# A change to a kernel

A Trainium2 kernel in raw Bass. Each change is traced through the code before it is run; then its result is given, and at the end why.

## The inputs

From the reference program:

~~~python
kernel_name = 'mk_decoder_postln_d1_seqx_r8_0f99c6'
~~~

The reference program's inputs, by name, type and shape:

~~~text
x: float32 [64, 64, 128]
ctx_1024: float32 [64, 64, 128]
L0_attn_W_dtw: float32 [64, 128]
L0_attn_W_dt: float32 [128, 64]
L0_attn_b_dt: float32 [128]
L0_attn_A_log: float32 [128, 16]
L0_attn_W_B: float32 [16, 128]
L0_attn_W_C: float32 [16, 128]
L0_attn_Dp: float32 [128]
L0_attn_ln_g: float32 [128]
L0_attn_ln_b: float32 [128]
L0_attn_W_out: float32 [128, 128]
L0_xattn_igate_kernel: float32 [384, 4]
L0_xattn_igate_bias: float32 [4]
L0_xattn_fgate_kernel: float32 [384, 4]
L0_xattn_fgate_bias: float32 [4]
L0_xattn_outnorm_scale: float32 [128]
L0_ffn_gate_w: float32 [128, 8]
L0_ffn_w1: float32 [8, 128, 512]
L0_ffn_w3: float32 [8, 128, 512]
L0_ffn_w2: float32 [8, 512, 128]
~~~

## The kernel

This version passes the check below. Parts that the changes do not touch are left out, as marked.

~~~python
import concourse.bass as bass
from concourse import mybir
from contextlib import ExitStack
def decoder_layer(nc, x_tok, x_T, ctx_tok, ctx_T, W_dtw_T, W_dt_T, b_dt, A_log, W_BC_T, Dp, ln_g, ln_b, W_out_T,
                  gate_kernel, gate_bias, outnorm, router_w, w1, w3, w2, out):
    f32, bf16, i32 = mybir.dt.float32, mybir.dt.bfloat16, mybir.dt.int32
    ALU, ACT, AX = mybir.AluOpType, mybir.ActivationFunctionType, mybir.AxisListType
    ds = bass.ds
    P = 128
    D, T = x_T.shape
    S = 64
    N = A_log.shape[1]
    R = W_dtw_T.shape[1]
    CH = 512
    NCH = T // CH
    TB = CH // P
    H = 4
    NT = T // P
    BIG = 1.0e30
    ctx = ExitStack()
    with ctx:
        def sb(name, shape, dt=f32):
            return ctx.enter_context(nc.sbuf_tensor(name, shape, dt))
        def pb(name, shape):
            return ctx.enter_context(nc.psum_tensor(name, shape, f32))
        def sem(name):
            return ctx.enter_context(nc.semaphore(name))
# ... lines 28 to 40 left out
        ident = sb("ident", [P, P])
# ... lines 42 to 48 left out
        eps5 = sb("eps5", [P, 1])
        PAD = CH
        xT = sb("xT", [D, T])
        dx = sb("dx", [D, T + PAD])
        decay = sb("decay", [D, T + PAD])
# ... lines 54 to 59 left out
        c_sb = sb("c_sb", [D, 2, CH])
        hc = sb("hc", [D, 2, CH])
# ... lines 62 to 66 left out
        st = sb("st", [P, TB, 6])
        mv = sb("mv", [P, TB, 2])
        lv = sb("lv", [P, TB])
        rstd = sb("rstd", [P, TB])
        st2 = sb("st2", [P, TB, 6])
        mv2 = sb("mv2", [P, TB, 2])
        lv2 = sb("lv2", [P, TB])
# ... lines 74 to 77 left out
        x1_all = sb("x1_all", [P, NCH + 1, TB, D])
        x1T_all = sb("x1T_all", [D, T + PAD])
# ... lines 80 to 107 left out
        sq = sb("sq", [P, TB * H, S // 2])
        flat3 = lambda v: v[:].rearrange("p a b -> p (a b)")
        pabs, pexp, plog, prel = flat3(hv), flat3(cen), flat3(sq), flat3(x1c)
# ... lines 111 to 137 stand in the diff
        pC = pb("pC", [P, 2, CH])
        py = pb("py", [P, CH])
        pq = pb("pq", [P, CH])
        ld_w, ld_x, ld_g = sem("ld_w"), sem("ld_x"), sem("ld_g")
        s_memset, s_const, s_const2 = sem("s_memset"), sem("s_const"), sem("s_const2")
        s_setup_pe, s_proj, s_aexp = sem("s_setup_pe"), sem("s_proj"), sem("s_aexp")
        s_A = sem("s_A")
        s_dtp, s_dts, s_pre, s_bcp = sem("s_dtp"), sem("s_dts"), sem("s_pre"), sem("s_bcp")
        s_abs, s_ex, s_log, s_rel, s_dl, s_dx, s_dec = (sem("s_abs"), sem("s_ex"), sem("s_log"), sem("s_rel"),
                                                        sem("s_dl"), sem("s_dx"), sem("s_dec"))
        s_b1, s_b2, s_b3, s_b4 = sem("s_b1"), sem("s_b2"), sem("s_b3"), sem("s_b4")
        B_ready, C_ready, a_ready, C_copied = sem("B_ready"), sem("C_ready"), sem("a_ready"), sem("C_copied")
        u_done, h_done, hc_done, y_acc = sem("u_done"), sem("h_done"), sem("hc_done"), sem("y_acc")
        y_copied, p_done, p_copied, st_done = sem("y_copied"), sem("p_done"), sem("p_copied"), sem("st_done")
        mv_done, lv_done, rs_done, z_done = sem("mv_done"), sem("lv_done"), sem("rs_done"), sem("z_done")
        xc_done = sem("xc_done")
        st2_done, mv2_done, lv2_done, rs2_done, x1_done = (sem("st2_done"), sem("mv2_done"), sem("lv2_done"),
                                                           sem("rs2_done"), sem("x1_done"))
        x1T_done, x1T_copied, g_done, g_copied = sem("x1T_done"), sem("x1T_copied"), sem("g_done"), sem("g_copied")
        ld_chunk, ld_ctx, x1_kept, x1T_kept = sem("ld_chunk"), sem("ld_ctx"), sem("x1_kept"), sem("x1T_kept")
        s_reset = sem("s_reset")
        s_bc = sem("s_bc")
        s_out = sem("s_out")
# ... lines 161 to 166 stand in the diff
        qk_done, lm1, lm2, D_done, C_done, av_done = (sem("qk_done"), sem("lm1"), sem("lm2"), sem("D_done"),
                                                      sem("C_done"), sem("av_done"))
        n_step, cen_done, sq_done, vsum_done, vlog_done, vrs_done = (sem("n_step"), sem("cen_done"), sem("sq_done"),
                                                                     sem("vsum_done"), sem("vlog_done"), sem("vrs_done"))
        sc_done, zb_done, mvb_done, lvb_done, rsb_done, x2_done = (sem("sc_done"), sem("zb_done"), sem("mvb_done"),
                                                                   sem("lvb_done"), sem("rsb_done"), sem("x2_done"))
# ... lines 173 to 186 stand in the diff
        @block.sync
# ... lines 188 to 193 stand in the diff
                             (gbias[:], gate_bias.broadcast_to([P, 2 * H]))):
                sp.dma_start(dst, src).then_inc(ld_w, 16)
            sp.dma_start(xT[:, :], x_T).then_inc(ld_x, 16)
            sp.dma_start(xbuf[:], x_blocks[:, 0]).then_inc(ld_chunk, 16)
            sp.dma_start(cT_st[:], ctx_T[:, 0:CH]).then_inc(ld_ctx, 16)
            sp.dma_start(onorm[:], outnorm.broadcast_to([P, D])).then_inc(ld_f, 16)
            sp.dma_start(rw[:], router_w).then_inc(ld_f, 16)
            sp.dma_start(w3_sb[:], w3.rearrange("e d f -> d e f")).then_inc(ld_f, 16)
# ... lines 202 to 224 left out
            with sp.Fori(0, NCH) as c:
# ... lines 226 to 228 left out
                sp.dma_start(x1Tc[:], x1T_all[:, ds(c * CH + CH, CH)]).then_inc(b_x1, 16)
                sp.dma_start(cTc[:], ctx_T[:, ds(c * CH, CH)]).then_inc(b_x1, 16)
                for j in range(2):
                    sp.dma_start(hc[:].rearrange("p a (m s) -> p (a m) s", s=S)[64 * j:64 * j + 64],
                                 m_v[j, ds(c, 1)].broadcast_to([64, TB * H, S])
                                 ).then_inc(b_mb, 16)
                for b in range(TB):
                    sp.dma_start(V1[:, H * b:H * b + H, 0:S // 2],
# ... lines 237 to 253 stand in the diff
            nc.gpsimd.memset(sel[:], 0.0).then_inc(s_memset, 1)
            nc.gpsimd.memset(eps5[:], 1e-5).then_inc(s_const, 1)
            pool.wait_ge(s_memset, 2)
            nc.gpsimd.affine_select(out=ident[:], in_=ident[:], compare_op=ALU.not_equal, fill=1.0, base=0,
                                    pattern=[[-1, P]], channel_multiplier=1).then_inc(s_const, 1)
            for part in range(3):
                pool.wait_ge(s_const, 2 + part)
                v = sel[2 * N * part:2 * N * (part + 1), :, :]
                nc.gpsimd.affine_select(out=v, in_=v, compare_op=ALU.not_equal, fill=1.0, base=0,
                                        pattern=[[-1, 2 * N], [0, P]], channel_multiplier=1).then_inc(s_const, 1)
# ... lines 264 to 277 left out
            with pool.Fori(0, NCH) as c:
                for n in range(N):
# ... lines 280 to 282 left out
                    pool.wait_ge(h_done, k + 1 + ONE)
                    pool.wait_ge(C_copied, k + 1)
                    pool.wait_ge(y_acc, k + 1)
                    nc.gpsimd.tensor_tensor(hc[:, n % 2], h[:, n % 2], c_sb[:, n % 2], ALU.mult).then_inc(hc_done, 1)
            residual(NCH)
            pool.wait_ge(hc_done, NCH * N + 2)
            nc.gpsimd.memset(tri[:], 1.0).then_inc(g_const, 1)
# ... lines 290 to 310 stand in the diff
                pool.wait_ge(lm2, c + ONE)
                nc.gpsimd.tensor_tensor(lmask.rearrange("p (m s) -> p m s", s=S), maskT[:].unsqueeze(1).to_broadcast(v16),
                                        mb.rearrange("p (m s) -> p m s", s=S), ALU.subtract).then_inc(lm1, 1)
                pool.wait_ge(cen_done, c + 1)
                nc.gpsimd.tensor_tensor(sq[:], cen[:], cen[:], ALU.mult).then_inc(sq_done, 1)
# ... lines 316 to 321 stand in the diff
            nc.tensor.matmul(pq[:, 0:D], center[:], gw[:], start=True, stop=True)
            nc.tensor.matmul(pq[:, D:2 * D], lnb_rep[:], wout[:], start=True, stop=True).then_inc(s_const2, 1)
            pe.wait_ge(s_proj, 1)
            pe.wait_ge(ld_x, 16)
            with pe.Fori(0, NCH) as c:
                x_c = xT[:, ds(c * CH, CH)]
                pe.wait_ge(s_dts, c + ONE)
                close_wait(pe)
# ... lines 330 to 382 left out
            with pe.Fori(0, NCH) as c:
                for n in range(N):
# ... lines 385 to 393 left out
                    if n == 0:
                        pe.wait_ge(y_copied, c + 1)
                        nc.tensor.matmul(py[:], diag_dp[:], xT[:, ds(c * CH, CH)], start=True, stop=False)
                    nc.tensor.matmul(py[:], ident[:], hc[:, n % 2], start=False, stop=(n == N - 1)).then_inc(y_acc, 1)
# ... lines 398 to 404 stand in the diff
            pe.wait_ge(gate_step, 5)
            nc.tensor.transpose(pC[:, 1, 0:P], mrow[:], ident[:]).then_inc(gate_step, 1)
            pe.wait_ge(E_ready, 1)
            HD = D // H
            with pe.Fori(0, NCH) as c:
                pe.wait_ge(b_x1, 48 * c + 48)
                pe.wait_ge(C_done, c + ONE)
# ... lines 412 to 424 left out
                for b in range(TB):
                    for j in range(2):
                        for hh in range(H):
                            m = b * H + hh
                            last = nc.tensor.matmul(pC[S * j:S * j + S, b // 2, ((b % 2) * H + hh) * (HD + 1):((b % 2) * H + hh + 1) * (HD + 1)],
                                                    Cm[S * j:S * j + S, m * S:m * S + S], V1[S * j:S * j + S, m],
                                                    start=True, stop=True)
                last.then_inc(av_done, 1)
# ... lines 433 to 470 stand in the diff
            act.wait_ge(ld_w, 16 * 11)
            nc.scalar.activation(Aneg[:], alog[:], ACT.Exp).then_inc(s_aexp, 1)
            with act.Fori(0, NCH) as c:
                act.wait_ge(s_dtp, c + 1)
                act.wait_ge(s_pre, c + ONE)
                nc.scalar.copy(dt_sb[:], pa[0:R, 0]).then_inc(s_dts, 1)
                act.wait_ge(s_rel, c + 1 + ONE)
                nc.scalar.activation(pabs, pB[:, 0], ACT.Abs, bias=bdt[:]).then_inc(s_abs, 1)
# ... lines 479 to 534 left out
            act.wait_ge(g_copied, NCH + 1 + ONE)
# ... lines 536 to 539 left out
            nc.scalar.activation(gexp[:], gabs[:], ACT.Exp, scale=-1.0).then_inc(act_step, 1)
            act.wait_ge(act_step, 2)
# ... lines 542 to 547 stand in the diff
                nc.scalar.activation(Dm, lmask, ACT.Exp).then_inc(D_done, 1)
                act.wait_ge(vsum_done, c + 1)
                nc.scalar.activation(vlog[:], vsum[:], ACT.Ln, scale=float(H) / D, bias=eps5[:]).then_inc(vlog_done, 1)
                act.wait_ge(vlog_done, c + 1)
                nc.scalar.activation(vrs[:], vlog[:], ACT.Exp, scale=-0.5).then_inc(vrs_done, 1)
                act.wait_ge(mvb_done, c + 1)
                nc.scalar.activation(lv[:], mv[:, :, 1], ACT.Ln, bias=eps5[:]).then_inc(lvb_done, 1)
# ... lines 555 to 573 stand in the diff
            dve.wait_ge(s_const, 9)
            nc.vector.memset(py[:], 0.0).then_inc(y_acc, 2)
            nc.vector.tensor_scalar(gw[:], wout[:], lng[:], None, ALU.mult)
            nc.vector.tensor_copy(lnb_rep[:], lnb[:].to_broadcast([D, P]))
            nc.vector.tensor_scalar(diag_dp[:], ident[:], dp[:], None, ALU.mult)
            nc.vector.tensor_copy(proj[:, D:2 * D], ident[:])
            nc.vector.tensor_tensor(gkv[:], gk[:, 1], gk[:, 2], ALU.add).then_inc(s_setup_pe, 1)
# ... lines 581 to 685 left out
            nc.vector.tensor_tensor(g_sb[:].rearrange(v3, h=H), gv[:, :, 0:H], pq[:, 0:NG].rearrange(v3, h=H),
                                    ALU.subtract).then_inc(gate_step, 1)
            dve.wait_ge(gate_step, 4)
            nc.vector.tensor_tensor_scan(mrow[:], fence[:], pC[:, 0, 0:P], 0.0, ALU.add, ALU.max).then_inc(gate_step, 1)
# ... lines 690 to 692 left out
            nc.vector.tensor_tensor(nlog[:], cs_sb[:], pC[:, 1, 0:NG], ALU.add).then_inc(gate_step, 1)
            dve.wait_ge(E_ready, 1)
# ... lines 695 to 700 stand in the diff
                lm = lmask.rearrange("p (m s) -> p m s", s=S)
                close_wait(dve)
                nc.vector.tensor_tensor(lm, lm, g_c, ALU.add).then_inc(lm2, 1)
                dve.wait_ge(D_done, c + 1)
                dve.wait_ge(qk_done, c + 1)
                scale = float(HD) ** -0.5
                for hh in range(H):
                    bank = (pa if hh < 2 else pB)[:, hh % 2, 0:TB * S].rearrange("p (b s) -> p b s", s=S)
# ... lines 709 to 744 left out
                for b in range(TB):
                    last = nc.vector.bn_stats(st[:, b], z[:, b])
                last.then_inc(stb_done, 1)
                dve.wait_ge(stb_done, c + 1)
                close_wait(dve)
                for b in range(TB):
                    last = nc.vector.bn_aggr(mv[:, b], st[:, b])
# ... lines 752 to 836 stand in the diff
    ("ctx_tok", lambda i: i["ctx_1024"].reshape(4096, 128)),
    ("ctx_T", lambda i: i["ctx_1024"].reshape(4096, 128).T),
    ("W_dtw_T", lambda i: i["L0_attn_W_dtw"].T),
    ("W_dt_T", lambda i: i["L0_attn_W_dt"].T),
# ... lines 841 to 875 left out
~~~

## The check

Each version is built for the chip and then run in the instruction-level simulator with its race detector on. The run must end, and the outputs must be finite and agree with the reference within bounds. A version can fail by a data race, a semaphore race, a deadlock, NaN or inf, wrong values, a read of memory that it has not written, or a refusal by the build. The simulator fills memory that was never written with NaN and refuses most reads of bytes that still belong to an earlier tile.

## Change 1, to the kernel above

~~~diff
--- before.py
+++ after.py
@@ -111,27 +111,68 @@
         delta = x1Tc[:]
         E, F = w1.shape[0], w1.shape[2]
         FB = F // P
-        x2_st = sb("x2_st", [P, TB, D])
+        K2 = 2
+        REG = T + P
+        NTIL = K2 * T // P + E
+        NTAB = NTIL + 1
+        SPARE = NTAB - K2 * T // P
+        ROW = D + 2
+        x2r = sb("x2r", [P, K2, TB, ROW])
         x2T_st = sb("x2T_st", [D, CH])
         rw = sb("rw", [D, E])
-        logits = sb("logits", [P, NCH, TB, E])
         w1_sb = decay[:, 0:E * F].rearrange("p (e f) -> p e f", e=E)
         w3_sb = sb("w3_sb", [D, E, F])
         w2_sb = x1T_all[:, 0:E * F].rearrange("p (e f d) -> p e f d", e=E, f=FB)
         rank = sb("rank", [P, E])
-        top = sb("top", [P, 2, NT])
-        tie = sb("tie", [P, NT, E])
-        tmax = sb("tmax", [P, NT])
-        hot = sb("hot", [P, 2, NT, E])
-        rest = sb("rest", [P, NT, E])
-        share = sb("share", [P, 2, NT])
-        wi = sb("wi", [P, NCH, TB, E])
+        lgc = sb("lgc", [P, TB, E])
+        top = sb("top", [P, K2, TB])
+        tie = sb("tie", [P, TB, E])
+        tmax = sb("tmax", [P, TB])
+        hot = sb("hot", [P, K2, TB, E])
+        rest = sb("rest", [P, TB, E])
+        mask = sb("mask", [P, TB, E], bf16)
+        tri_s = sb("tri_s", [P, P], bf16)
+        ones = sb("ones", [P, P], bf16)
+        share = sb("share", [P, 3, TB])
+        pos = sb("pos", [P, TB, E])
+        carry = sb("carry", [P, E])
+        hp = sb("hp", [P, K2 * TB, E])
+        posf = sb("posf", [P, K2 * TB])
+        idx = sb("idx", [P, K2 * TB], i32)
+        destf = sb("destf", [P, K2, TB])
+        regbase = sb("regbase", [P, E])
+        cnt = sb("cnt", [P, E])
+        kstep = sb("kstep", [P, E, T // P])
+        kcmp = sb("kcmp", [P, E, T // P])
+        ntl = sb("ntl", [P, E])
+        cum = sb("cum", [P, E])
+        onesf = sb("onesf", [P, E])
+        skip = sb("skip", [P, E])
+        zif = sb("zif", [P, E])
+        zidx = sb("zidx", [P, E], i32)
+        pcol = sb("pcol", [P, 1])
+        zrow = sb("zrow", [P, ROW])
+        tix = sb("tix", [P, NTAB])
+        tge = sb("tge", [P, NTAB, E])
+        tw = sb("tw", [P, NTAB, E])
+        tsum = sb("tsum", [P, 2, NTAB])
+        eoff = sb("eoff", [P, NTAB], i32)
+        rowt = sb("rowt", [P, NTAB], i32)
+        ffn = x1_all[:].rearrange("p c b d -> p (c b d)")
+        xin = ffn[:, 0:4 * D].rearrange("p (a d) -> p a d", a=4)
+        xgT = ffn[:, 512:1024].rearrange("p (a d) -> p a d", a=4)
+        hs = ffn[:, 1024:2048].rearrange("p (a f) -> p a f", a=2)
+        hT = ffn[:, 2048:3072].rearrange("p (a f) -> p a f", a=2)
+        yt = ffn[:, 3072:3584].rearrange("p (a d) -> p a d", a=4)
         sil = u
-        hT = x1_all[:].rearrange("p c b d -> p (c b d)")[:, 0:2 * FB * CH].rearrange("p (a f c) -> p a f c", a=2, f=FB)
-        acc = sb("acc", [P, TB, D])
-        zf = sb("zf", [P, TB, D])
+        meta = sb("meta", [P, 4, 2])
+        y0b, y1b, zf = h, c_sb, hc
         x2_all = xT
-        x2T_all = dx
+        w1_flat = decay[:, 0:E * F]
+        w3_flat = w3_sb[:].rearrange("p e f -> p (e f)")
+        w2_flat = x1T_all[:, 0:E * F]
+        xg_dram = nc.dram_tensor("xg_dram", (E * REG + SPARE * P, ROW), f32, kind="Internal").ap()
+        y2_dram = nc.dram_tensor("y2_dram", (K2 * T + P, D), f32, kind="Internal").ap()
         m_dram = nc.dram_tensor("m_dram", (NG, P), f32, kind="Internal").ap()
         pa = pb("pa", [P, 2, CH])
         pB = pb("pB", [P, 2, CH])
@@ -161,6 +202,16 @@
         x_blocks = x_tok.rearrange("(c b p) d -> p c b d", p=P, b=TB)
         out_blocks = out.rearrange("(c b p) d -> p c b d", p=P, b=TB)
         passed, act_step, b_free, hv_done, stb_done = sem("passed"), sem("act_step"), sem("b_free"), sem("hv_done"), sem("stb_done")
+        sc_sem, r_step, r_exp, mask_done, rk_done, x2r_done, idx_done = (sem("sc_sem"), sem("r_step"), sem("r_exp"),
+                                                                         sem("mask_done"), sem("rk_done"),
+                                                                         sem("x2r_done"), sem("idx_done"))
+        t_step, tab_done, zero_out, x_in, m_in, xT_tr, xT_cp = (sem("t_step"), sem("tab_done"), sem("zero_out"),
+                                                                [sem(f"x_in{r}") for r in range(4)], [sem(f"m_in{r}") for r in range(4)], sem("xT_tr"), sem("xT_cp"))
+        up_done, sil_done, mul_done, hT_tr, hT_cp, dn_done, y_cp, y_out = (
+            sem("up_done"), sem("sil_done"), sem("mul_done"), sem("hT_tr"), sem("hT_cp"), sem("dn_done"), sem("y_cp"),
+            [sem(f"y_out{r}") for r in range(4)])
+        y_in, zsum, fst, fmv, frs, fz, spread_rdy = ([sem(f"y_in{r}") for r in range(2)], sem("zsum"), sem("fst"), sem("fmv"), sem("frs"),
+                                                     sem("fz"), sem("spread_rdy"))
         gate_step, g_const, m_ready, m_stored, E_ready = (sem("gate_step"), sem("g_const"), sem("m_ready"),
                                                           sem("m_stored"), sem("E_ready"))
         b_x1, b_x1T, b_cT, b_v, b_mb = sem("b_x1"), sem("b_x1T"), sem("b_cT"), sem("b_v"), sem("b_mb")
@@ -173,14 +224,10 @@
         x2T_done, x2T_copied, lg_done, lg_copied, x2_kept, x2T_kept = (sem("x2T_done"), sem("x2T_copied"),
                                                                        sem("lg_done"), sem("lg_copied"),
                                                                        sem("x2_kept"), sem("x2T_kept"))
-        ld_f, r_step, r_exp, wi_ready = sem("ld_f"), sem("r_step"), sem("r_exp"), sem("wi_ready")
-        h_up, sil_done, hT_done, dn_done, acc_done = (sem("h_up"), sem("sil_done"), sem("hT_done"), sem("dn_done"),
-                                                      sem("acc_done"))
-        f_step, f_mv, f_lv, f_rs, f_z, f_out = (sem("f_step"), sem("f_mv"), sem("f_lv"), sem("f_rs"), sem("f_z"),
-                                                sem("f_out"))
+        ld_f = sem("ld_f")
         ONE = 1
-        primed = (s_dts, s_b2, s_abs, s_rel, s_pre, s_dl, z_done, g_copied, p_done, x1T_kept, x1_kept, x1T_done, h_done,
-                  b_free, lm2, C_done, hv_done, lg_copied, x2_kept, x2T_kept, hT_done, acc_done, s_out)
+        primed = (hT_cp, s_dts, s_b2, s_abs, s_rel, s_pre, s_dl, z_done, g_copied, p_done, x1T_kept, x1_kept, x1T_done, h_done,
+                  b_free, lm2, C_done, hv_done, lg_copied, x2_kept, r_exp)
         def close_wait(engine):
             engine.sem_inc(passed, 1)
         block = ctx.enter_context(nc.Block())
@@ -188,6 +235,10 @@
         def _(sp):
             for started in primed:
                 sp.sem_inc(started, ONE)
+            sp.sem_inc(mul_done, 2)
+            sp.sem_inc(dn_done, 1)
+            sp.sem_inc(y_cp, 2)
+            sp.sem_inc(xT_tr, 4)
             for dst, src in ((wdtw[:], W_dtw_T), (wdt[:], W_dt_T), (bdt[:], b_dt), (alog[:], A_log),
                              (wbc[:], W_BC_T), (dp[:], Dp), (lng[:], ln_g), (lnb[:], ln_b), (wout[:], W_out_T),
                              (gk[:], gate_kernel.rearrange("(s p) g -> p s g", p=P)),
@@ -237,17 +288,58 @@
                                  c_blocks[:, ds(c, 1), b].rearrange("p c (h e) -> p (c h) e", h=H)).then_inc(b_v, 16)
                 sp.wait_ge(x2_done, c + 1)
                 close_wait(sp)
-                sp.dma_start(x2_all[:, ds(c * CH, CH)], x2_st[:].rearrange("p b d -> p (b d)")).then_inc(x2_kept, 16)
-                sp.wait_ge(x2T_copied, c + 1)
-                close_wait(sp)
-                sp.dma_start(x2T_all[:, ds(c * CH, CH)], x2T_st[:]).then_inc(x2T_kept, 16)
+                sp.dma_start(x2_all[:, ds(c * CH, CH)].rearrange("p (b d) -> p b d", b=TB),
+                             x2r[:, 0, :, 0:D]).then_inc(x2_kept, 16)
             sp.wait_ge(b_free, NCH + ONE)
             sp.dma_start(w2_sb, w2.rearrange("e (b p) d -> p e b d", p=P)).then_inc(ld_f, 16)
-            with sp.Fori(0, NCH) as c:
-                sp.wait_ge(f_z, c + 1)
+            sp.wait_ge(tab_done, 1)
+            sp.dma_start(xg_dram[E * REG:, :].rearrange("(n p) r -> p n r", p=P),
+                         zrow[:].unsqueeze(1).to_broadcast([P, SPARE, ROW])).then_inc(zero_out, 16)
+            sp.wait_ge(zero_out, 16)
+            sp.wait_ge(sc_sem, 128 * NCH + 16 * E + 16)
+            sp.wait_ge(x2_kept, 16 * NCH + ONE)
+            def load_x(q, slot):
+                i = 4 * q + slot
+                sp.wait_ge(xT_tr, i - 3 + 4)
                 close_wait(sp)
-                sp.dma_start(out_blocks[:, ds(c, 1)].rearrange("p c b d -> p (c b) d"), zf[:]).then_inc(s_out, 16)
-            sp.wait_ge(s_out, 16 * NCH + ONE)
+                row = sp.value_load(rowt[0:1, ds(i, 1)], min_val=0, max_val=E * REG + (SPARE - 1) * P)
+                sp.dma_start(xin[:, slot % 4], xg_dram[ds(row, P), 0:D]).then_inc(x_in[slot % 4], 16)
+            def load_meta(q, slot):
+                i = 4 * q + slot
+                sp.wait_ge(y_out[slot % 4], 16 * (q + slot // 4 + 1))
+                close_wait(sp)
+                row = sp.value_load(rowt[0:1, ds(i, 1)], min_val=0, max_val=E * REG + (SPARE - 1) * P)
+                sp.dma_start(meta[:, slot % 4], xg_dram[ds(row, P), D:ROW]).then_inc(m_in[slot % 4], 16)
+            sp.wait_ge(tab_done, 2)
+            load_x(0, 0)
+            with sp.Fori(0, NTIL // 4) as it:
+                for r in range(4):
+                    i = it * 4 + r
+                    load_x(it, r + 1)
+                    load_meta(it, r)
+            for r in range(4):
+                sp.wait_ge(y_out[r], 16 * (NTIL // 4 + 1))
+            y_blocks = y2_dram[0:K2 * T].rearrange("(k c b p) d -> k p c b d", k=K2, p=P, b=TB)
+            v4 = "p (b d) -> p b d"
+            def fetch(c, slot):
+                sp.dma_start(y0b[:, slot].rearrange(v4, b=TB), y_blocks[0][:, ds(c, 1)].rearrange("p c b d -> p (c b) d")
+                             ).then_inc(y_in[slot], 16)
+                sp.dma_start(y1b[:, slot].rearrange(v4, b=TB), y_blocks[1][:, ds(c, 1)].rearrange("p c b d -> p (c b) d")
+                             ).then_inc(y_in[slot], 16)
+            def store(c, slot):
+                sp.wait_ge(fz, c + 1)
+                close_wait(sp)
+                sp.dma_start(out_blocks[:, ds(c, 1)].rearrange("p c b d -> p (c b) d"),
+                             zf[:, slot].rearrange(v4, b=TB)).then_inc(s_out, 16)
+            fetch(0, 0)
+            fetch(1, 1)
+            with sp.Fori(0, NCH // 2 - 1) as it:
+                for r in range(2):
+                    store(it * 2 + r, r)
+                    fetch(it * 2 + r + 2, r)
+            store(NCH - 2, 0)
+            store(NCH - 1, 1)
+            sp.wait_ge(s_out, 16 * NCH)
         @block.gpsimd
         def _(pool):
             nc.gpsimd.memset(ident[:], 0.0).then_inc(s_memset, 1)
@@ -290,21 +382,44 @@
             nc.gpsimd.memset(fence[:], 0.0).then_inc(g_const, 1)
             nc.gpsimd.memset(maskT[:], 0.0).then_inc(g_const, 1)
             nc.gpsimd.memset(V1[:, :, S // 2:], 1.0).then_inc(g_const, 1)
-            nc.gpsimd.memset(acc[:], 0.0).then_inc(g_const, 1)
-            pool.wait_ge(g_const, 5)
+            nc.gpsimd.memset(zrow[:, 0:D], 0.0).then_inc(g_const, 1)
+            nc.gpsimd.memset(zrow[:, D + 1:], 0.0).then_inc(g_const, 1)
+            nc.gpsimd.memset(ones[:], 1.0).then_inc(g_const, 1)
+            nc.gpsimd.memset(onesf[:], 1.0).then_inc(g_const, 1)
+            nc.gpsimd.memset(tri_s[:], 1.0).then_inc(g_const, 1)
+            pool.wait_ge(g_const, 9)
             nc.gpsimd.memset(fence[:, 0:P:S], -BIG).then_inc(g_const, 1)
-            for e in range(E):
-                nc.gpsimd.memset(rank[:, e:e + 1], float(E - e)).then_inc(g_const, 1)
+            imprecise = dict(allow_small_or_imprecise_dtypes=True)
+            nc.gpsimd.iota(rank[:], pattern=[[-1, E]], base=E, channel_multiplier=0, **imprecise).then_inc(g_const, 1)
+            nc.gpsimd.iota(regbase[:], pattern=[[REG, E]], base=0, channel_multiplier=0, **imprecise).then_inc(g_const, 1)
+            nc.gpsimd.iota(carry[:], pattern=[[REG, E]], base=0, channel_multiplier=0, **imprecise).then_inc(g_const, 1)
+            nc.gpsimd.iota(destf[:], pattern=[[T, K2], [P, TB]], base=0, channel_multiplier=1,
+                           **imprecise).then_inc(g_const, 1)
+            nc.gpsimd.iota(kstep[:], pattern=[[0, E], [P, T // P]], base=0, channel_multiplier=0,
+                           **imprecise).then_inc(g_const, 1)
+            nc.gpsimd.iota(tix[:], pattern=[[1, NTAB]], base=0, channel_multiplier=0, **imprecise).then_inc(g_const, 1)
+            nc.gpsimd.iota(pcol[:], pattern=[[0, 1]], base=0, channel_multiplier=1, **imprecise).then_inc(g_const, 1)
+            nc.gpsimd.iota(zrow[:, D:D + 1].bitcast(i32), pattern=[[0, 1]], base=K2 * T,
+                           channel_multiplier=1).then_inc(g_const, 1)
+            nc.gpsimd.affine_select(out=tri_s[:], in_=tri_s[:], compare_op=ALU.is_gt, fill=0.0, base=0,
+                                    pattern=[[1, P]], channel_multiplier=-1).then_inc(g_const, 1)
             nc.gpsimd.affine_select(out=tri[:], in_=tri[:], compare_op=ALU.is_ge, fill=0.0, base=0,
                                     pattern=[[1, P]], channel_multiplier=-1).then_inc(g_const, 1)
-            pool.wait_ge(g_const, 7 + E)
+            pool.wait_ge(g_const, 20)
             nc.gpsimd.memset(tri[0:S, S:P], 0.0).then_inc(g_const, 1)
-            pool.wait_ge(g_const, 8 + E)
+            pool.wait_ge(g_const, 21)
             for j in range(2):
                 nc.gpsimd.affine_select(out=maskT[S * j:S * j + S], in_=maskT[S * j:S * j + S], compare_op=ALU.is_ge,
                                         fill=-BIG, base=0, pattern=[[1, S]],
                                         channel_multiplier=-1).then_inc(g_const, 1)
-                pool.wait_ge(g_const, 9 + E + j)
+                pool.wait_ge(g_const, 22 + j)
+            nothing = bass.IndirectOffsetOnAxis(ap=zrow[:, D:D + 1].bitcast(i32), axis=0)
+            nc.gpsimd.indirect_dma_start(out=xg_dram, out_offset=nothing, in_=zrow[:], in_offset=None).then_inc(sc_sem, 16)
+            for ahead in range(4):
+                nc.gpsimd.indirect_dma_start(out=y2_dram, out_offset=nothing, in_=zrow[:, 0:D],
+                                             in_offset=None).then_inc(y_out[ahead], 16)
+                pool.wait_ge(y_out[ahead], 16)
+            pool.wait_ge(sc_sem, 16)
             v16 = [P, TB * H, S]
             with pool.Fori(0, NCH) as c:
                 pool.wait_ge(b_mb, 32 * c + 32)
@@ -316,6 +431,31 @@
                 pool.wait_ge(sc_done, 2 * c + 1)
                 nc.gpsimd.tensor_tensor(z[:], hv[:].rearrange("p (b h) e -> p b (h e)", b=TB), x1c[:],
                                         ALU.add).then_inc(zb_done, 1)
+                pool.wait_ge(x2r_done, 2 * c + 2)
+                pool.wait_ge(idx_done, c + 1)
+                close_wait(pool)
+                for k in range(K2):
+                    for b in range(TB):
+                        m = k * TB + b
+                        nc.gpsimd.indirect_dma_start(
+                            out=xg_dram, out_offset=bass.IndirectOffsetOnAxis(ap=idx[:, m:m + 1], axis=0),
+                            in_=x2r[:, k, b], in_offset=None).then_inc(sc_sem, 16)
+            pool.wait_ge(tab_done, 1)
+            for e in range(E):
+                nc.gpsimd.indirect_dma_start(
+                    out=xg_dram, out_offset=bass.IndirectOffsetOnAxis(ap=zidx[:, e:e + 1], axis=0),
+                    in_=zrow[:], in_offset=None).then_inc(sc_sem, 16)
+            def scatter(q, slot):
+                i = 4 * q + slot
+                pool.wait_ge(y_cp, i + 1 + 2)
+                pool.wait_ge(m_in[slot % 4], 16 * (q + slot // 4 + 1))
+                close_wait(pool)
+                nc.gpsimd.indirect_dma_start(
+                    out=y2_dram, out_offset=bass.IndirectOffsetOnAxis(ap=meta[:, slot % 4, 0:1].bitcast(i32), axis=0),
+                    in_=yt[:, slot % 4], in_offset=None).then_inc(y_out[slot % 4], 16)
+            with pool.Fori(0, NTIL // 4) as it:
+                for r in range(4):
+                    scatter(it, r)
         @block.tensor
         def _(pe):
             pe.wait_ge(s_setup_pe, 1)
@@ -398,7 +538,7 @@
             for n in range(N):
                 tail(NCH, n)
             pe.wait_ge(gate_step, 1)
-            pe.wait_ge(g_const, 10 + E)
+            pe.wait_ge(g_const, 23)
             nc.tensor.matmul(pq[:, 0:NG], tri[:], lfg[:], start=True, stop=True).then_inc(gate_step, 1)
             pe.wait_ge(gate_step, 3)
             nc.tensor.transpose(pC[:, 0, 0:P], g_sb[:], ident[:]).then_inc(gate_step, 1)
@@ -433,38 +573,82 @@
                 pe.wait_ge(x2_done, c + 1)
                 pe.wait_ge(lg_copied, c + ONE)
                 for b in range(TB):
-                    last = nc.tensor.transpose(pq[:, b * P:(b + 1) * P], x2_st[:, b], ident[:])
+                    last = nc.tensor.transpose(pq[:, b * P:(b + 1) * P], x2r[:, 0, b, 0:D], ident[:])
                 last.then_inc(x2T_done, 1)
                 pe.wait_ge(x2T_copied, c + 1)
                 for b in range(TB):
                     last = nc.tensor.matmul(py[:, b * E:(b + 1) * E], x2T_st[:, b * P:(b + 1) * P], rw[:], start=True,
                                             stop=True)
                 last.then_inc(lg_done, 1)
-            pe.wait_ge(x2T_kept, 16 * NCH + ONE)
-            pe.wait_ge(ld_f, 80)
-            pe.wait_ge(r_step, 100)
-            NU = E * FB
-            with pe.Fori(0, NCH) as c:
-                x_c = x2T_all[:, ds(c * CH, CH)]
-                def down(e):
-                    pe.wait_ge(hT_done, c * NU + (e + 1) * FB)
-                    pe.wait_ge(acc_done, c * E + e - 1 + ONE + 1)
-                    for b in range(TB):
-                        for f in range(FB):
-                            last = nc.tensor.matmul((pC, pC)[0][:, e % 2, b * D:(b + 1) * D], hT[:, e % 2, f, b * P:(b + 1) * P],
-                                                    w2_sb[:, e, f], start=(f == 0), stop=(f == FB - 1))
-                    last.then_inc(dn_done, 1)
-                for e in range(E):
-                    for f in range(FB):
-                        i = e * FB + f
-                        pe.wait_ge(hT_done, c * NU + i - 1 + ONE + 1)
-                        close_wait(pe)
-                        nc.tensor.matmul(pa[:, i % 2], w1_sb[:, e, f * P:(f + 1) * P], x_c, start=True, stop=True)
-                        nc.tensor.matmul(pB[:, i % 2], w3_sb[:, e, f * P:(f + 1) * P], x_c, start=True,
-                                         stop=True).then_inc(h_up, 1)
-                    if e > 0:
-                        down(e - 1)
-                down(E - 1)
+                pe.wait_ge(mask_done, c + 1)
+                pe.wait_ge(x2T_copied, c + 1)
+                nc.tensor.matmul(pq[:, 0:TB * E], tri_s[:], mask[:].rearrange("p b e -> p (b e)"), start=True, stop=False)
+                for b in range(TB):
+                    left = TB - 1 - b
+                    if left:
+                        nc.tensor.matmul(pq[:, (b + 1) * E:TB * E].rearrange("p (b e) -> p b e", e=E), ones[:],
+                                         mask[:, b].unsqueeze(1).to_broadcast([P, left, E]), start=False, stop=left == 1)
+                for b in range(TB):
+                    last = nc.tensor.matmul(py[:, TB * E:(TB + 1) * E], ones[:], mask[:, b], start=(b == 0),
+                                            stop=(b == TB - 1))
+                last.then_inc(rk_done, 1)
+            pe.wait_ge(ld_f, 64)
+            pe.wait_ge(tab_done, 2)
+            tiles = dict(min_val=0, max_val=(E - 1) * F)
+            def up(q, slot):
+                i = 4 * q + slot
+                pe.wait_ge(xT_cp, i + 1)
+                pe.wait_ge(mul_done, i - 1 + 2)
+                close_wait(pe)
+                eo = pe.value_load(eoff[0:1, ds(i, 1)], **tiles)
+                lhs = xgT[:, slot % 4]
+                nc.tensor.matmul(pa[:, slot % 2], lhs, w1_flat[:, ds(eo, F)], start=True, stop=True)
+                nc.tensor.matmul(pB[:, slot % 2], lhs, w3_flat[:, ds(eo, F)], start=True, stop=True).then_inc(up_done, 1)
+            def turn_h(q, slot):
+                i = 4 * q + slot
+                pe.wait_ge(mul_done, i + 1 + 2)
+                pe.wait_ge(hT_cp, i + ONE)
+                for f in range(FB):
+                    last = nc.tensor.transpose(pC[:, 0, f * P:(f + 1) * P], hs[:, slot % 2, f * P:(f + 1) * P], ident[:])
+                last.then_inc(hT_tr, 1)
+            def down(q, slot):
+                i = 4 * q + slot
+                pe.wait_ge(hT_cp, i + 1 + ONE)
+                pe.wait_ge(y_cp, i - 1 + 2)
+                close_wait(pe)
+                eo = pe.value_load(eoff[0:1, ds(i, 1)], **tiles)
+                o = (pC[:, 1] if slot % 2 else py[:])[:, 0:D]
+                for f in range(FB):
+                    last = nc.tensor.matmul(o, hT[:, slot % 2, f * P:(f + 1) * P], w2_flat[:, ds(eo + f * D, D)],
+                                            start=(f == 0), stop=(f == FB - 1))
+                last.then_inc(dn_done, 1)
+            def turn_x(q, slot):
+                i = 4 * q + slot
+                pe.wait_ge(x_in[slot % 4], 16 * (q + slot // 4 + 1))
+                pe.wait_ge(xT_cp, i)
+                nc.tensor.transpose(pq[:, 0:P], xin[:, slot % 4], ident[:]).then_inc(xT_tr, 1)
+            pe.wait_ge(x_in[0], 16)
+            nc.tensor.transpose(pq[:, 0:P], xin[:, 0], ident[:]).then_inc(xT_tr, 1)
+            turn_x(0, 1)
+            up(0, 0)
+            up(0, 1)
+            turn_h(0, 0)
+            turn_x(0, 2)
+            with pe.Fori(0, (NTIL - 4) // 4) as it:
+                for r in range(4):
+                    i = it * 4 + 1 + r
+                    up(it, r + 2)
+                    turn_h(it, r + 1)
+                    down(it, r)
+                    turn_x(it, r + 3)
+            for i in range(NTIL - 3, NTIL):
+                if i + 1 < NTIL:
+                    up(0, i + 1)
+                turn_h(0, i)
+                down(0, i - 1)
+                if i + 2 < NTIL:
+                    turn_x(0, i + 2)
+            down(0, NTIL - 1)
         @block.scalar
         def _(act):
             nc.scalar.preload_act_table_set("natural_log_exp_and_others")
@@ -542,6 +726,7 @@
             nc.scalar.activation(glog[:], gexp[:], ACT.Ln, bias=1.0).then_inc(act_step, 1)
             act.wait_ge(gate_step, 7)
             nc.scalar.activation(floor_[:], nlog[:], ACT.Exp, scale=-1.0).then_inc(E_ready, 1)
+            NR, RS = 26, 13
             with act.Fori(0, NCH) as c:
                 act.wait_ge(lm2, c + 1 + ONE)
                 act.wait_ge(C_done, c + ONE)
@@ -555,19 +740,47 @@
                 act.wait_ge(lvb_done, c + 1)
                 nc.scalar.activation(rstd[:], lv[:], ACT.Exp, scale=-0.5).then_inc(rsb_done, 1)
                 act.wait_ge(x2T_done, c + 1)
-                act.wait_ge(x2T_kept, 16 * c + ONE)
                 nc.scalar.copy(x2T_st[:], pq[:]).then_inc(x2T_copied, 1)
-            act.wait_ge(r_step, 50)
-            nc.scalar.activation(share[:, 1], share[:, 0], ACT.Exp).then_inc(r_exp, 1)
+                nc.scalar.copy(x2r[:, 1, :, 0:D], x2r[:, 0, :, 0:D]).then_inc(x2r_done, 1)
+                act.wait_ge(r_step, NR * c + RS)
+                nc.scalar.activation(share[:, 1], share[:, 0], ACT.Exp).then_inc(r_exp, 1)
+            def gate_act(q, slot):
+                i = 4 * q + slot
+                act.wait_ge(up_done, i + 1)
+                act.wait_ge(mul_done, i - 1 + 2)
+                nc.scalar.activation(sil[:, slot % 2], pa[:, slot % 2], ACT.Silu).then_inc(sil_done, 1)
+            def copy_hT(q, slot):
+                i = 4 * q + slot
+                act.wait_ge(hT_tr, i + 1)
+                act.wait_ge(dn_done, i - 1 + 1)
+                nc.scalar.copy(hT[:, slot % 2], pC[:, 0]).then_inc(hT_cp, 1)
+            def weigh(q, slot):
+                i = 4 * q + slot
+                act.wait_ge(dn_done, i + 1 + 1)
+                act.wait_ge(m_in[slot % 4], 16 * (q + slot // 4 + 1))
+                act.wait_ge(y_out[slot % 4], 16 * (q + slot // 4 + 1))
+                o = (pC[:, 1] if slot % 2 else py[:])[:, 0:D]
+                nc.scalar.activation(yt[:, slot % 4], o, ACT.Copy, scale=meta[:, slot % 4, 1:2]).then_inc(y_cp, 1)
+            gate_act(0, 0)
+            gate_act(0, 1)
+            copy_hT(0, 0)
+            with act.Fori(0, (NTIL - 4) // 4) as it:
+                for r in range(4):
+                    i = it * 4 + 1 + r
+                    gate_act(it, r + 2)
+                    copy_hT(it, r + 1)
+                    weigh(it, r)
+            for i in range(NTIL - 3, NTIL):
+                if i + 1 < NTIL:
+                    gate_act(0, i + 1)
+                copy_hT(0, i)
+                weigh(0, i - 1)
+            weigh(0, NTIL - 1)
             with act.Fori(0, NCH) as c:
-                for e in range(E):
-                    for f in range(FB):
-                        i = e * FB + f
-                        act.wait_ge(h_up, c * E * FB + i + 1)
-                        act.wait_ge(hT_done, c * E * FB + i - 1 + ONE + 1)
-                        nc.scalar.activation(sil[:, i % 2], pa[:, i % 2], ACT.Silu).then_inc(sil_done, 1)
-                act.wait_ge(f_mv, c + 1)
-                nc.scalar.activation(lv2[:], lv[:], ACT.Sqrt).then_inc(f_rs, 1)
+                act.wait_ge(fmv, c + 1)
+                nc.scalar.activation(lv[:], mv[:, :, 1], ACT.Ln, bias=eps5[:]).then_inc(frs, 1)
+                act.wait_ge(frs, 2 * c + 1)
+                nc.scalar.activation(rstd[:], lv[:], ACT.Exp, scale=-0.5).then_inc(frs, 1)
         @block.vector
         def _(dve):
             dve.wait_ge(ld_w, 16 * 11)
@@ -695,6 +908,7 @@
             HD = D // H
             M = TB * H
             NSTEP = 6
+            NR, RS = 26, 13
             with dve.Fori(0, NCH) as c:
                 dve.wait_ge(lm1, c + 1)
                 g_c = g_sb[:, ds(c * M, M)].unsqueeze(2).to_broadcast([P, M, S])
@@ -752,85 +966,123 @@
                 last.then_inc(mvb_done, 1)
                 dve.wait_ge(rsb_done, c + 1)
                 dve.wait_ge(x2_kept, 16 * c + ONE)
-                for b in range(TB):
-                    last = nc.vector.tensor_scalar(x2_st[:, b], z[:, b], mv[:, b, 0:1], rstd[:, b:b + 1],
+                dve.wait_ge(sc_sem, 128 * c + 16)
+                for b in range(TB):
+                    last = nc.vector.tensor_scalar(x2r[:, 0, b, 0:D], z[:, b], mv[:, b, 0:1], rstd[:, b:b + 1],
                                                    ALU.subtract, ALU.mult)
                 last.then_inc(x2_done, 1)
                 dve.wait_ge(lg_done, c + 1)
+                step = [0]
+                def link(ins, n_inc=1):
+                    step[0] += 1
+                    ins.then_inc(r_step, 1)
+                    dve.wait_ge(r_step, NR * c + step[0])
+                wide = [P, TB, E]
+                link(nc.vector.tensor_copy(lgc[:], py[:, 0:TB * E].rearrange("p (b e) -> p b e", e=E)))
+                src = lgc[:]
+                for k in range(K2):
+                    link(nc.vector.tensor_reduce(top[:, k], src, AX.X, ALU.max))
+                    link(nc.vector.tensor_tensor(tie[:], src, top[:, k].unsqueeze(2).to_broadcast(wide), ALU.is_equal))
+                    link(nc.vector.tensor_tensor(tie[:], tie[:], rank[:].unsqueeze(1).to_broadcast(wide), ALU.mult))
+                    link(nc.vector.tensor_reduce(tmax[:], tie[:], AX.X, ALU.max))
+                    link(nc.vector.tensor_tensor(hot[:, k], tie[:], tmax[:].unsqueeze(2).to_broadcast(wide), ALU.is_equal))
+                    if k == 0:
+                        link(nc.vector.scalar_tensor_tensor(rest[:], hot[:, 0], -BIG, lgc[:], ALU.mult, ALU.add))
+                        src = rest[:]
+                link(nc.vector.tensor_tensor(share[:, 0], top[:, 1], top[:, 0], ALU.subtract))
+                assert step[0] == RS
+                nc.vector.tensor_tensor(mask[:], hot[:, 0], hot[:, 1], ALU.add).then_inc(mask_done, 1)
+                link(nc.vector.tensor_copy(x2r[:, :, :, D].bitcast(i32), destf[:]))
+                link(nc.vector.tensor_scalar(destf[:], destf[:], float(CH), None, ALU.add))
+                dve.wait_ge(r_exp, c + 1 + ONE)
+                link(nc.vector.tensor_scalar(share[:, 0], share[:, 1], 1.0, None, ALU.add))
+                link(nc.vector.reciprocal(share[:, 2], share[:, 0]))
+                link(nc.vector.tensor_copy(x2r[:, 0, :, D + 1], share[:, 2]))
+                link(nc.vector.tensor_tensor(x2r[:, 1, :, D + 1], share[:, 1], share[:, 2], ALU.mult))
+                dve.sem_inc(x2r_done, 1)
+                dve.wait_ge(rk_done, c + 1)
+                link(nc.vector.tensor_tensor(pos[:], pq[:, 0:TB * E].rearrange("p (b e) -> p b e", e=E),
+                                             carry[:].unsqueeze(1).to_broadcast(wide), ALU.add))
+                link(nc.vector.tensor_tensor(carry[:], carry[:], py[:, TB * E:(TB + 1) * E], ALU.add))
+                for k in range(K2):
+                    link(nc.vector.tensor_tensor(hp[:, k * TB:(k + 1) * TB], hot[:, k], pos[:], ALU.mult))
+                link(nc.vector.tensor_reduce(posf[:], hp[:], AX.X, ALU.add))
+                nc.vector.tensor_copy(idx[:], posf[:]).then_inc(idx_done, 1)
+                dve.sem_inc(lg_copied, 1)
+                dve.sem_inc(b_free, 1)
+                dve.sem_inc(r_step, NR - step[0])
+            steps = [0]
+            def tlink(ins):
+                steps[0] += 1
+                ins.then_inc(t_step, 1)
+                dve.wait_ge(t_step, steps[0])
+            dve.wait_ge(idx_done, NCH)
+            tlink(nc.vector.tensor_scalar(zif[:], carry[:], pcol[:], None, ALU.add))
+            tlink(nc.vector.tensor_copy(zidx[:], zif[:]))
+            dve.sem_inc(tab_done, 1)
+            tlink(nc.vector.tensor_tensor(cnt[:], carry[:], regbase[:], ALU.subtract))
+            tlink(nc.vector.tensor_tensor(kcmp[:], cnt[:].unsqueeze(2).to_broadcast([P, E, T // P]), kstep[:], ALU.is_gt))
+            tlink(nc.vector.tensor_reduce(ntl[:], kcmp[:], AX.X, ALU.add))
+            tlink(nc.vector.tensor_tensor_scan(cum[:], onesf[:], ntl[:], 0.0, ALU.mult, ALU.add))
+            tlink(nc.vector.tensor_scalar(skip[:], ntl[:], -float(P), float(REG), ALU.mult, ALU.add))
+            tshape = [P, NTAB, E]
+            tlink(nc.vector.tensor_tensor(tge[:], tix[:].unsqueeze(2).to_broadcast(tshape),
+                                          cum[:].unsqueeze(1).to_broadcast(tshape), ALU.is_ge))
+            tlink(nc.vector.tensor_tensor(tw[:], tge[:], skip[:].unsqueeze(1).to_broadcast(tshape), ALU.mult))
+            tlink(nc.vector.tensor_reduce(tsum[:, 0], tge[:], AX.X, ALU.add))
+            tlink(nc.vector.tensor_reduce(tsum[:, 1], tw[:], AX.X, ALU.add))
+            tlink(nc.vector.tensor_scalar(tsum[:, 0], tsum[:, 0], float(E - 1), float(F), ALU.min, ALU.mult))
+            tlink(nc.vector.scalar_tensor_tensor(tsum[:, 1], tix[:], float(P), tsum[:, 1], ALU.mult, ALU.add))
+            tlink(nc.vector.tensor_copy(eoff[:], tsum[:, 0]))
+            tlink(nc.vector.tensor_copy(rowt[:], tsum[:, 1]))
+            dve.sem_inc(tab_done, 1)
+            def product_h(q, slot):
+                i = 4 * q + slot
+                dve.wait_ge(sil_done, i + 1)
+                nc.vector.tensor_tensor(hs[:, slot % 2], sil[:, slot % 2], pB[:, slot % 2], ALU.mult).then_inc(mul_done, 1)
+            def copy_xT(q, slot):
+                i = 4 * q + slot
+                dve.wait_ge(xT_tr, i + 1 + 4)
+                nc.vector.tensor_copy(xgT[:, slot % 4], pq[:, 0:P]).then_inc(xT_cp, 1)
+            copy_xT(0, 0)
+            copy_xT(0, 1)
+            product_h(0, 0)
+            product_h(0, 1)
+            copy_xT(0, 2)
+            with dve.Fori(0, (NTIL - 4) // 4) as it:
+                for r in range(4):
+                    i = it * 4 + 1 + r
+                    product_h(it, r + 2)
+                    copy_xT(it, r + 3)
+            for i in range(NTIL - 3, NTIL):
+                if i + 1 < NTIL:
+                    product_h(0, i + 1)
+                if i + 2 < NTIL:
+                    copy_xT(0, i + 2)
+            def finish(it, slot):
+                c = 2 * it + slot
+                dve.wait_ge(y_in[slot], 32 * (it + 1))
                 close_wait(dve)
-                nc.vector.tensor_copy(logits[:, ds(c, 1)].rearrange("p c b e -> p (c b e)"), py[:, 0:TB * E]
-                                      ).then_inc(lg_copied, 1)
-                dve.wait_ge(lg_copied, c + 1 + ONE)
-                dve.sem_inc(b_free, 1)
-            step = [0]
-            def link(ins):
-                step[0] += 1
-                ins.then_inc(r_step, 1)
-                dve.wait_ge(r_step, step[0])
-            wide = [P, NT, E]
-            lg = logits[:].rearrange("p c b e -> p (c b) e")
-            dve.wait_ge(lg_copied, NCH + ONE)
-            src = lg
-            for i in range(2):
-                link(nc.vector.tensor_reduce(top[:, i], src, AX.X, ALU.max))
-                link(nc.vector.tensor_tensor(tie[:], src, top[:, i].unsqueeze(2).to_broadcast(wide), ALU.is_equal))
-                link(nc.vector.tensor_tensor(tie[:], tie[:], rank[:].unsqueeze(1).to_broadcast(wide), ALU.mult))
-                link(nc.vector.tensor_reduce(tmax[:], tie[:], AX.X, ALU.max))
-                link(nc.vector.tensor_tensor(hot[:, i], tie[:], tmax[:].unsqueeze(2).to_broadcast(wide), ALU.is_equal))
-                if i == 0:
-                    link(nc.vector.scalar_tensor_tensor(rest[:], hot[:, 0], -BIG, lg, ALU.mult, ALU.add))
-                    src = rest[:]
-            link(nc.vector.tensor_tensor(share[:, 0], top[:, 1], top[:, 0], ALU.subtract))
-            ready = 50 - step[0]
-            dve.sem_inc(r_step, ready)
-            dve.wait_ge(r_exp, 1)
-            step[0] = 50
-            link(nc.vector.tensor_scalar(tmax[:], share[:, 1], 1.0, None, ALU.add))
-            link(nc.vector.reciprocal(share[:, 0], tmax[:]))
-            link(nc.vector.tensor_tensor(share[:, 1], share[:, 1], share[:, 0], ALU.mult))
-            for i in range(2):
-                link(nc.vector.tensor_tensor(hot[:, i], hot[:, i], share[:, i].unsqueeze(2).to_broadcast(wide), ALU.mult))
-            link(nc.vector.tensor_tensor(wi[:].rearrange("p c b e -> p (c b) e"), hot[:, 0], hot[:, 1], ALU.add))
-            dve.sem_inc(r_step, 100 - step[0])
-            with dve.Fori(0, NCH) as c:
-                def gather(e):
-                    dve.wait_ge(dn_done, c * E + e + 1)
-                    dve.wait_ge(acc_done, c * E + e + ONE)
-                    close_wait(dve)
-                    for b in range(TB):
-                        src = x2_all[:, ds(c * CH + b * D, D)] if e == 0 else acc[:, b]
-                        last = nc.vector.scalar_tensor_tensor(acc[:, b], pC[:, e % 2, b * D:(b + 1) * D],
-                                                              wi[:, ds(c, 1), b, e:e + 1].rearrange("p c e -> p (c e)"), src, ALU.mult, ALU.add)
-                    last.then_inc(acc_done, 1)
-                for e in range(E):
-                    for f in range(FB):
-                        i = e * FB + f
-                        dve.wait_ge(sil_done, c * E * FB + i + 1)
-                        if e >= 2 or True:
-                            dve.wait_ge(dn_done, c * E + e - 1) if e >= 1 else None
-                        nc.vector.tensor_tensor(hT[:, e % 2, f], sil[:, i % 2], pB[:, i % 2], ALU.mult).then_inc(hT_done, 1)
-                    if e > 0:
-                        gather(e - 1)
-                gather(E - 1)
-                dve.wait_ge(acc_done, c * E + E + ONE)
-                for b in range(TB):
-                    last = nc.vector.bn_stats(st[:, b], acc[:, b])
-                last.then_inc(f_step, 1)
-                dve.wait_ge(f_step, 3 * c + 1)
+                nc.vector.tensor_tensor(y0b[:, slot], y0b[:, slot], x2_all[:, ds(c * CH, CH)], ALU.add).then_inc(zsum, 1)
+                dve.wait_ge(zsum, 2 * c + 1)
+                nc.vector.tensor_tensor(y0b[:, slot], y0b[:, slot], y1b[:, slot], ALU.add).then_inc(zsum, 1)
+                dve.wait_ge(zsum, 2 * c + 2)
+                for b in range(TB):
+                    last = nc.vector.bn_stats(st[:, b], y0b[:, slot, b * D:(b + 1) * D])
+                last.then_inc(fst, 1)
+                dve.wait_ge(fst, c + 1)
                 close_wait(dve)
                 for b in range(TB):
                     last = nc.vector.bn_aggr(mv[:, b], st[:, b])
-                last.then_inc(f_step, 1)
-                dve.wait_ge(f_step, 3 * c + 2)
-                nc.vector.tensor_scalar(lv[:], mv[:, :, 1], 1e-5, None, ALU.add).then_inc(f_mv, 1)
-                dve.wait_ge(f_rs, c + 1)
-                nc.vector.reciprocal(rstd[:], lv2[:]).then_inc(f_step, 1)
-                dve.wait_ge(f_step, 3 * c + 3)
-                dve.wait_ge(s_out, 16 * c + ONE)
-                for b in range(TB):
-                    last = nc.vector.tensor_scalar(zf[:, b], acc[:, b], mv[:, b, 0:1], rstd[:, b:b + 1],
-                                                   ALU.subtract, ALU.mult)
-                last.then_inc(f_z, 1)
+                last.then_inc(fmv, 1)
+                dve.wait_ge(frs, 2 * c + 2)
+                for b in range(TB):
+                    last = nc.vector.tensor_scalar(zf[:, slot, b * D:(b + 1) * D], y0b[:, slot, b * D:(b + 1) * D],
+                                                   mv[:, b, 0:1], rstd[:, b:b + 1], ALU.subtract, ALU.mult)
+                last.then_inc(fz, 1)
+            with dve.Fori(0, NCH // 2) as it:
+                for r in range(2):
+                    finish(it, r)
 _LAYOUT = [
     ("x_tok", lambda i: i["x"].reshape(4096, 128)),
     ("x_T", lambda i: i["x"].reshape(4096, 128).T),
~~~

### Trace

1. The diff, hunk by hunk.
- Tiles: the dense FFN buffers go. `x2r`, the routing tables, `xg_dram` and `y2_dram` come in. `ffn` views reuse `x1_all`, and `y0b, y1b, zf = h, c_sb, hc`.
- Semaphores: the old FFN set goes, a new set comes in, and `primed` changes (gains `hT_cp`, `r_exp`; loses `s_out`, `x2T_kept`, `hT_done`, `acc_done`).
- SP: extra priming, spare rows zeroed, `load_x`, `load_meta`, `fetch`, `store`.
- Pool: constants by iota, scatters into `xg_dram` and `y2_dram`.
- PE: rank matmuls, then `up`, `turn_h`, `down`, `turn_x` on `pa`, `pB`, `pC`, `pq`, `py`. The weight wait becomes `ld_f, 64`.
- ACT: second copy of `x2r`, exp, `gate_act`, `copy_hT`, `weigh`, final Ln and Exp.
- DVE: per-chunk routing, tables, `product_h`, `copy_xT`, `finish`.

2. Sizes. T=4096, so NCH=8 and TB=4. `hs` gives 1024 columns to two halves and is multiplied with a 512-column bank, so F=512 and FB=4. With E=8, NTIL=72, NTAB=73, SPARE=9 and REG=4224. The last `ffn` view ends at 3584, and `x1_all` has 9·4·128=4608 columns. The views fit. The sum of SBUF cannot be formed from the printed lines.

3. Do the Pool counts agree? The four older memsets and five new ones make 9, which is the first wait. Fence is 10, the seven fp32 iotas run to 17, `zrow` iota is 18, `tri_s` 19, `tri` 20. The corner memset is 21, the masks 22 and 23. PE waits 23. All constants are therefore complete before `gate_step` advances to 2, and DVE follows that chain.

4. Routing trip. Links: one copy, five for k=0, `rest`, five for k=1, and the difference make 13=RS. Then come metadata and destf (15), four share steps (19), pos and carry (21), two `hp` (23), posf (24). The final `sem_inc` of 26-24=2 ends each trip at 26. ACT's `NR * c + RS` is 13, 39, ..., 195, reached each time. `r_exp` starts at 1 and DVE asks c+2: balanced.

5. May `x2r` or `idx` be overwritten under a scatter? DVE waits `sc_sem, 128 * c + 16`. One priming scatter plus eight per chunk give exactly that, so the previous chunk's reads are finished. ACT's copy into `x2r[:, 1]` follows `x2T_done`, itself after `x2_done`. Both are covered.

6. Rank PSUM. `pq[:, 0:32]` is written after `x2T_copied`, so ACT has left the bank. `py[:, 32:40]` is written after `mask_done`, which follows DVE's read of the logits. The first matmul covers all 32 pq columns with start=True and later ones accumulate. The `start` in py clears bits of finished logits only.

7. Table ends. For t=72 with at least 64 used tiles, the row is E·REG + at most 8·128, equal to the declared maximum. The expert offset is capped at 7·F. `load_x` reaches i=72 at most, inside `rowt`.

8. Pipeline, i=0, a middle i and i=71. `up(0)` waits `mul_done`≥1 with 2 primed. In general `up(i)` needs product i-2, which frees `pa` and `pB` half i%2. `down(i)` needs `weigh(i-2)`. `copy_hT(i)` needs `down(i-2)`. The Fori runs 17 trips: up 2..69, turn_h 1..68, down 0..67, turn_x 3..70. The tail adds up 70,71, turn_h 69..71, down 68..71, turn_x 71. All 72 are covered and no cycle shows.

9. `product_h(i)` writes `hs[i%2]` without waiting for `hT_tr`. Is `turn_h(i-2)` finished? `sil_done` i+1 follows `up(i)`, which PE issues after `turn_h(i-2)`. The Trainium skill (TensorE) states that MATMULs start and complete in program order, so the read is over. `xgT` is covered by the same order.

10. `meta` and `yt` slots. `y_out[r]` starts at 16; trip q asks 16(q+1), so the scatter four tiles back is complete before either is rewritten. `weigh` precedes that scatter through `y_cp`.

11. Weights. The old wait was `pe.wait_ge(ld_f, 80)`; the new one is 64. No line incrementing `ld_f` is removed. Printed increments are `onorm`, `rw`, `w3_sb` and `w2_sb`, 64 in all. Since the passing code met 80, at least 16 more come from left-out lines, and `w1` has no printed load. The `w2_sb` load is SP's last printed `ld_f` DMA, after `b_free, NCH + ONE`. With the other loads landed, `ld_f` already holds 64 before `w2` adds anything.

12. Does another wait cover `w2`? PE next waits `tab_done, 2`, a DVE count with no link to that DMA. SP afterwards waits `tab_done`, `zero_out`, `sc_sem`, `x2_kept`, none of which `w2` increments. `x_in` comes from a later SP DMA. The Trainium skill (DMA) says completion is not FIFO per issuing engine and that a later DMA's completion does not show an earlier one's writes landed. So `down(0)`, reading `w2_flat[:, ds(eo + f * D, D)]`, is not ordered after the DMA writing `x1T_all`. The suspicion stands.

13. Could it instead be a semaphore race? If the first 64 was not already known to PE, by a wait or through a later SP load that it awaited, `w2`'s increments could stand in for another load's at this wait. An earlier `ld_f` wait for `rw` is not printed. The unordered `w2` bytes remain either way.

14. Final stage. `finish` writes `zf[:, slot]` at chunk c with no wait on `s_out`; the old `s_out, 16 * c + ONE` wait is gone. `y_in` shows only the later fetch, issued after store c-2 on SP. Within one engine's queue a later completion does imply earlier reads are finished, and both transfers span 128 partitions. That rests on queue order rather than on the store's own semaphore, so it is a weaker second suspicion.

15. Weighing. Counts, slots and bounds close, and no deadlock was found. The clear fault is the lowered `ld_f` wait, which leaves the `w2` load unordered with `down`. It is met before the `zf` reuse. A data race is forecast, with a semaphore race on `ld_f` the next candidate. A pass would require the detector to accept SP queue order as completion order.

Verdict before the run: it fails with a data race (chance of passing: 27 in 100).

### Result

The version failed with a data race.

~~~text
RaceCondition: Single-core race (core 0)
WRITE(y2_dram) without proper synchronization with prior op WRITE(y2_dram) that updates y_out3 to 288, but this WRITE only waited on y_out3 >= 272. Both are SDMA packets (numbered per (queue, engine) ring, over the whole run, in the order their producers registered them): prior is packet #144 on SWDGE queue 0 (qPoolDynamic) engine 4; current is packet #145 on SWDGE queue 0 (qPoolDynamic) engine 0: different SDMA engines of one queue, and nothing but a waited semaphore orders packets across engines. Remedy: wait the earlier DMA's semaphore before issuing the later one, or keep every packet of o [cut]
Prior Instruction I-790 :  PL DMACopy out=[dt.float32@y2_dram_set:[[128, 8320], [1, 128]]] in=[dt.float32@x1_all_set+3456:[[4608, 128], [1, 128]], dt.int32@meta_set+6:[[8, 128], [1, 1]], R[Pool_last_index_788]] queue=qPoolDynamic mode=Copy oob_is_err=True cce_op=AluOpType.bypass single_packet=False ant_dge_precooked=False  update:S[y_out3]+=16
Current Instruction I-766 :  PL DMACopy out=[dt.float32@y2_dram_set:[[128, 8320], [1, 128]]] in=[dt.float32@x1_all_set+3072:[[4608, 128], [1, 128]], dt.int32@meta_set:[[8, 128], [1, 1]], R[Pool_last_index_764]] queue=qPoolDynamic mode=Copy oob_is_err=True cce_op=AluOpType.bypass single_packet=False ant_dge_precooked=False  update:S[y_out0]+=16
~~~

## Trying a fix

The prior write takes `y_out3` to 288 = 16 + 16·17: the scatter of tile 67. The current write uses `y_out0`; only 272 was awaited on `y_out3`, so it is tile 68. Pad rows get destination `K2 * T + p` from the `zrow` iota, through `zidx` for an expert's tail and `zero_out` for spare tiles. Adjacent tiles with pad rows therefore hit the same `y2_dram` rows, likely tile 67's tail and spare tile 68. `scatter` waits for `y_cp` and `m_in`, which cover only older scatters. Both come with the change; the message is cut near its end. A repair must order each scatter after the one before; a Pool wait does so and leaves the tables alone. The same slip, an unawaited DMA write, is step 12's `ld_f, 64`.

~~~diff
--- before.py
+++ after.py
@@ -450,4 +450,5 @@
                 pool.wait_ge(y_cp, i + 1 + 2)
                 pool.wait_ge(m_in[slot % 4], 16 * (q + slot // 4 + 1))
+                pool.wait_ge(y_out[(slot - 1) % 4], 16 * (q + (2 if slot else 1)))
                 close_wait(pool)
                 nc.gpsimd.indirect_dma_start(
@@ -593,5 +594,5 @@
                                             stop=(b == TB - 1))
                 last.then_inc(rk_done, 1)
-            pe.wait_ge(ld_f, 64)
+            pe.wait_ge(ld_f, 80)
             pe.wait_ge(tab_done, 2)
             tiles = dict(min_val=0, max_val=(E - 1) * F)
~~~

Slot 0 asks `y_out[3]` for 16(q+1), met by priming at q=0; slots 1 to 3 ask their predecessor for 16(q+2). Every scatter thus follows all earlier ones, and each wait names an earlier Pool DMA, so no cycle arises. The 80 was reachable before, and no `ld_f` increment was removed. What remains is the final stage, never reached under the detector: `zf` reuse rests on ring order between store and fetch, and the values are untested. Chance of passing: 77 in 100.

The patched version passed the check.

The pass confirms that the order added to `scatter` removes the reported race; the patched version was not run on a chip. The patch over-orders: real-token tiles lose their overlap too. "A repair must order each scatter" is false: separate dump rows would also do. "The same slip" at `ld_f, 64` is false, since `x_in[0]` covers `w2`; that edit leans on left-out loads, and no run tested it alone.

## Why change 1 failed

Sharing a queue does not order packets across SDMA engines: the message says so, and the Trainium skill (DMA) agrees. Before the change there was no `y2_dram`: DVE summed into `acc` in SBUF, each step waiting on `acc_done`.

On a chip only the checker objects: `y_blocks` reads `y2_dram[0:K2*T]`, so dump rows are never read (not run).

The trace in hindsight. The forecast was right, but by a wrong cause. The trace blamed the `w2` load; the reported race is between scatters.

Step 12 is false: "is not ordered after the DMA writing `x1T_all`". PE waits `x_in[0]`, from a later SP load. By the DMA page a semaphore increment lands after every earlier write from its SDMA engine. Both loads have 128 partitions outermost, so all 16 engines are covered. The page's counterexample is a later DMA on fewer engines. The failing run reported nothing on `w2`; the patched version waits for 80, so its pass says nothing of 64.

Step 10 rightly found the wait four tiles back, but never compared neighbouring tiles' destinations. The patched version leaves the lines of step 14's `zf` doubt alone and passes. Steps 11 and 13 rested on left-out `ld_f` lines. Step 13's close, that the unordered `w2` bytes "remain either way", and step 15's "clear fault" repeat step 12's error and are false with it. The counts in steps 2 to 8 hold.

To carry over. When indirect scatters run several deep on per-slot semaphores, work out the destination rows of neighbouring tiles, padding and dump rows included, since slot waits four deep, as here, leave each scatter unordered with the three before it.
